# A change to a kernel

A Trainium2 kernel in raw Bass. Each change is traced through the code before it is run; then its result is given, and at the end why.

## The inputs

From the reference program:

~~~python
kernel_name = 'mk_adaln_d4_jaxref_r8_b0ee57'
~~~

The reference program's inputs, by name, type and shape:

~~~text
L0_attn_x: float32 [2, 1024, 128]
L0_attn_in_proj_w: float32 [4, 384, 128]
L0_attn_in_proj_b: float32 [4, 384]
L0_attn_out_proj_w: float32 [4, 128, 128]
L0_attn_out_proj_b: float32 [4, 128]
L0_attn_ffn1_w: float32 [4, 512, 128]
L0_attn_ffn1_b: float32 [4, 512]
L0_attn_ffn2_w: float32 [4, 128, 512]
L0_attn_ffn2_b: float32 [4, 128]
L0_attn_ln1_w: float32 [4, 128]
L0_attn_ln1_b: float32 [4, 128]
L0_attn_ln2_w: float32 [4, 128]
L0_attn_ln2_b: float32 [4, 128]
L0_attn_final_w: float32 [128]
L0_attn_final_b: float32 [128]
L0_ffn_gate_w: float32 [16, 128]
L0_ffn_expert_w: float32 [16, 128, 128]
L0_ffn_expert_b: float32 [16, 128]
L0_c: float32 [2, 128]
L0_wmod: float32 [128, 768]
L1_attn_Wq: float32 [128, 128]
L1_attn_bq: float32 [128]
L1_attn_Wk: float32 [128, 128]
L1_attn_bk: float32 [128]
L1_attn_Wv: float32 [128, 128]
L1_attn_bv: float32 [128]
L1_attn_Wo: float32 [128, 128]
L1_attn_bo: float32 [128]
L1_attn_nrope_freq: float32 [1]
L1_ffn_router_w: float32 [8, 128]
L1_ffn_router_bias: float32 [8]
L1_ffn_sw1: float32 [128, 256]
L1_ffn_sw3: float32 [128, 256]
L1_ffn_sw2: float32 [256, 128]
L1_ffn_ew1: float32 [8, 128, 128]
L1_ffn_ew2: float32 [8, 128, 128]
L1_c: float32 [2, 128]
L1_wmod: float32 [128, 768]
L2_attn_diff: float32 [4, 128, 128]
L2_attn_h_in_proj_w: float32 [512, 128]
L2_attn_h_conv_w: float32 [256, 4]
L2_attn_h_conv_b: float32 [256]
L2_attn_h_x_proj_w: float32 [40, 256]
L2_attn_h_dt_proj_w: float32 [256, 8]
L2_attn_h_dt_proj_b: float32 [256]
L2_attn_h_A_log: float32 [256, 16]
L2_attn_h_D_param: float32 [256]
L2_attn_h_out_proj_w: float32 [128, 256]
L2_attn_d_in_proj_w: float32 [512, 128]
L2_attn_d_conv_w: float32 [256, 4]
L2_attn_d_conv_b: float32 [256]
L2_attn_d_x_proj_w: float32 [40, 256]
L2_attn_d_dt_proj_w: float32 [256, 8]
L2_attn_d_dt_proj_b: float32 [256]
L2_attn_d_A_log: float32 [256, 16]
L2_attn_d_D_param: float32 [256]
L2_attn_d_out_proj_w: float32 [128, 256]
L2_ffn_gate_w: float32 [8, 128]
L2_ffn_gate_b: float32 [8]
L2_ffn_w1: float32 [8, 128, 128]
L2_ffn_b1: float32 [8, 128]
L2_ffn_w2: float32 [8, 128, 128]
L2_ffn_b2: float32 [8, 128]
L2_ffn_w3: float32 [8, 128, 128]
L2_ffn_b3: float32 [8, 128]
L2_c: float32 [2, 128]
L2_wmod: float32 [128, 768]
L3_attn_Wq: float32 [128, 128]
L3_attn_bq: float32 [128]
L3_attn_Wk: float32 [128, 128]
L3_attn_bk: float32 [128]
L3_attn_Wv: float32 [128, 128]
L3_attn_bv: float32 [128]
L3_attn_Wo: float32 [128, 128]
L3_attn_bo: float32 [128]
L3_ffn_router_w1: float32 [128, 128]
L3_ffn_router_w2: float32 [128, 16]
L3_ffn_w1: float32 [16, 128, 256]
L3_ffn_w2: float32 [16, 128, 256]
L3_ffn_w3: float32 [16, 256, 128]
L3_c: float32 [2, 128]
L3_wmod: float32 [128, 768]
~~~

## The kernel

This version passes the check below. Parts that the changes do not touch are left out, as marked.

~~~python
from contextlib import ExitStack, contextmanager
import numpy as np
import concourse.bass as bass
from concourse import mybir
F32 = mybir.dt.float32
BF16 = mybir.dt.bfloat16
U32 = mybir.dt.uint32
ALU = mybir.AluOpType
ACT = mybir.ActivationFunctionType
AX_X = mybir.AxisListType.X
P = 128
B, T = 2, 1024
N = B * T
CH = 512
NCH = N // CH
NBLK = N // P
HEADS, DH = 16, 8
# ... lines 18 to 24 left out
GROUP = 4
NGRP = HEADS // GROUP
# ... lines 27 to 47 left out
def phase(nc, *names):
    with ExitStack() as ctx:
        sems = [ctx.enter_context(nc.semaphore(n)) for n in names]
        with nc.Block(no_gpsimd_drain=True) as block:
            yield (block, *sems)
        numbers = sorted(s.num for s in sems)
        cuts = [i for i in range(1, len(numbers)) if numbers[i] != numbers[i - 1] + 1]
        for a, b in zip([0, *cuts], [*cuts, len(numbers)]):
            nc.all_engine_barrier(sems_to_clear=range(numbers[a], numbers[b - 1] + 1))
def chunk(t, c):
    return t[:, c * CH:(c + 1) * CH]
# ... lines 59 to 63 left out
    def sb(name, shape, dt=F32):
        return ctx.enter_context(sbuf(nc, name, shape, dt))
    M.x = sb("x_T", [P, N])
    M.h = sb("h_T", [P, N])
    M.mean = sb("mean_weights", [P, P])
    M.ident = sb("ident", [P, P])
    M.ones = sb("ones_weights", [P, P])
    M.identb = sb("ident_bf16", [P, P], BF16)
    M.mask_kq = sb("mask_kq", [P, P], BF16)
    M.mask_row = sb("mask_row", [P, T])
    M.eps = sb("eps", [P, 1])
    M.mod = sb("mod", [P, 4, 6, B])
    M.ps = ctx.enter_context(nc.psum_tensor("ps", [P, 8, CH], F32))
# ... lines 77 to 87 left out
        pos = tmp.enter_context(sbuf(nc, "positions", [P, T], F32))
        ang = tmp.enter_context(sbuf(nc, "angle", [P, T], F32))
        half = tmp.enter_context(sbuf(nc, "half_angle", [P, T], F32))
# ... lines 91 to 167 left out
                step(dve.tensor_copy(c(8), rcol("turn")))
# ... lines 169 to 200 left out
class Plan:
# ... lines 202 to 206 left out
        self.NT = len(self.tasks)
        self.kbs = [4 * half + 4 for _, _, half, _ in self.tasks]
        self.slot, self.use = [], []
        seen = [0, 0]
        for _, _, half, _ in self.tasks:
# ... lines 212 to 217 left out
        half = self.tasks[tau][2]
# ... lines 219 to 224 left out
        self.task_first, self.task_end, at = [], [], 0
# ... lines 226 to 235 left out
        half = self.tasks[tau][2]
# ... lines 237 to 252 left out
    def lay_steps(self):
        NQ = 4 * self.layers + 4
        items = [self.side_items(q) for q in range(NQ)]
        at, ready = [0] * NQ, [0.0 if q < 4 else None for q in range(NQ)]
# ... lines 257 to 304 left out
        def add(task=None, t=None, units=(), first=(0, 0), cost=0.0):
# ... lines 306 to 329 left out
        turned = 0
# ... lines 331 to 343 left out
        done = 0.0
# ... lines 345 to 370 left out
        for s, step in enumerate(self.steps):
# ... lines 372 to 409 left out
        self.splits, total, self.split_at = [], 0, {}
# ... lines 411 to 457 left out
    def __init__(self, layers, ffn, rotate, slots, bias_rows, col, weights_at, affine, gain=None, tables=None, loads=()):
        self.layers, self.ffn, self.rotate, self.col = layers, ffn, rotate, col
        self.slots, self.bias_rows = slots, bias_rows
        self.weights_at, self.affine, self.gain, self.tables, self.loads = weights_at, affine, gain, tables, loads
def decoder(nc, M, D, F, W=None):
    SLOTS = F.slots
    plan = Plan(F.layers, F.ffn, F.rotate, SLOTS)
    col = F.col
    steps, tasks = plan.steps, plan.tasks
    S2_BANK, RING, O_BANK, SIDE = 3, 3, 6, 7
    ROWS = 4 * GROUP
    with ExitStack() as tmp:
        def sb(name, shape, dt=F32):
            return tmp.enter_context(sbuf(nc, name, shape, dt))
# ... lines 472 to 480 left out
        turned = sb("max_rows", [3 * ROWS, 2, P], BF16)
# ... lines 482 to 489 left out
        hid = sb("ffn_hidden", [P, 4, CH]) if F.ffn else None
        turn_a = sb("turn_plain", [P, CH]) if F.rotate else None
        turn_b = sb("turn_swapped", [P, CH]) if F.rotate else None
        update = sb("o_update", [P, 2, CH]) if F.gain else None
# ... lines 494 to 632 left out
                def turn(v, tau):
                    pe.wait_ge(max_split, plan.splits[tau])
                    if v >= RING:
                        pe.wait_ge(unit_done, v - RING + 1)
                    pe.matmul(M.ps[0:3 * ROWS, S2_BANK + v % RING, 0:P], m3[:, tau % 2].rearrange("p c r -> p (c r)"),
                              M.identb[:], start=True, stop=True).then_inc(s2_ready, 1)
# ... lines 639 to 840 left out
                def turn(v, tau):
                    act.wait_ge(s2_ready, v + 1)
                    if tau >= 2:
                        half = tasks[tau - 2][2]
                        act.wait_ge(rows_in[half][plan.slot[tau - 2]], 48 * (plan.use[tau - 2] + 1))
                    act.activation(turned[:, tau % 2, :], M.ps[0:3 * ROWS, S2_BANK + v % RING, 0:P],
                                   ACT.Copy).then_inc(unit_done, 1)
# ... lines 848 to 971 left out
def transformer(nc, M, D):
    with ExitStack() as ctx:
        W = ctx.enter_context(sbuf(nc, "l0_weights", [P, 2, L0_WIDTH], F32))
# ... lines 975 to 1017 left out
    def done(ins):
        ins.then_inc(sem, 1)
        count[0] += 1
        eng.wait_ge(sem, count[0])
    return done
class Norm:
    SIGNALS = ("mean_ready", "centred", "squared", "var_ready", "var_saved", "power_set", "rstd_ready", "rstd_spread",
               "scaled", "normed")
    PER = CH // P
    def __init__(self, nc, M, ctx, src, dst, scale, shift, mean_banks=(0, 1), spread_banks=(6, 7, 0, 1)):
        self.M, self.src, self.dst, self.scale_of, self.shift_of = M, src, dst, scale, shift
# ... lines 1029 to 1083 left out
        act.activation(chunk(self.dst, c), chunk(self.sqr, c), ACT.Identity, bias=self.shift_of(c // 2),
                       scale=self.scale_of(c // 2)).then_inc(self.normed, 1)
class Router:
    SIGNALS = ("ids_made", "logits_ready", "shifted", "exped", "chain", "parted", "turned", "gates_in")
    TURN_BANKS = (0, 1, 6, 7)
    def __init__(self, nc, M, D, ctx, E, kind, router, bias=None, full=False, bank=6):
        def sb(name, shape, dt=F32):
            return ctx.enter_context(sbuf(nc, name, shape, dt))
        self.bank = bank
        self.M, self.E, self.kind, self.router, self.bias = M, E, kind, router, bias
        self.lg = sb("logits", [P, NBLK, E])
        self.pr = sb("scores", [P, NBLK, E])
        self.sel = sb("selected", [P, NBLK, E])
        self.one = [sb("first_hot", [P, NBLK, E]), sb("second_hot", [P, NBLK, E])]
        self.stat = sb("row_stat", [P, NBLK])
        self.ok = sb("row_ok", [P, NBLK])
        self.top = sb("top8", [P, NBLK, 8])
        self.idx = sb("top8_at", [P, NBLK, 8], U32)
        self.idxf = sb("top8_at_f", [P, NBLK, 8])
# ... lines 1103 to 1108 left out
        self.rows = sb("spread_rows", [96, 16, P], BF16)
# ... lines 1110 to 1133 left out
        E, lg, pr, sel, one, stat, ok, top = (self.E, self.lg, self.pr, self.sel, self.one, self.stat, self.ok, self.top)
        w, w3 = self.w, self.w3
        done = steps(dve, self.chain)
# ... lines 1137 to 1185 left out
    def turn(self, pe, c):
        if c == 0:
            pe.wait_ge(self.parted, 1)
        for k in range(4):
            blk, at = 4 * c + k, slice(k * P, (k + 1) * P)
            if self.full is not None:
                pe.matmul(self.M.ps[96:96 + self.E, self.TURN_BANKS[c], at], self.w[:, blk, :], self.M.ident[:],
                          start=True, stop=True)
            mm = pe.matmul(self.M.ps[0:96, self.TURN_BANKS[c], at], self.w3[:, blk, :], self.M.identb[:], start=True,
                           stop=True)
        mm.then_inc(self.turned, 1)
# ... lines 1197 to 1203 left out
def moe_l0(nc, M, D):
    E, K, R, AHEAD, SINGLE = 16, 8, 24, 20, 10
# ... lines 1206 to 1208 left out
        def sb(name, shape, dt=F32):
            return ctx.enter_context(sbuf(nc, name, shape, dt))
# ... lines 1211 to 1399 left out
def moe_l1(nc, M, D):
    E, S = 8, 2
    with ExitStack() as ctx:
        def sb(name, shape, dt=F32):
            return ctx.enter_context(sbuf(nc, name, shape, dt))
        up = sb("experts_up", [P, E, P])
        down = sb("experts_down", [P, E, P])
# ... lines 1407 to 1411 left out
        silu = sb("shared_silu", [P, 2, CH])
        hid = sb("expert_hidden", [P, NCH * E, CH])
# ... lines 1414 to 1549 left out
def moe_l2(nc, M, D):
    E, TURN_AT = 8, 12
    with ExitStack() as ctx:
        def sb(name, shape, dt=F32):
            return ctx.enter_context(sbuf(nc, name, shape, dt))
        w = sb("experts", [P, 3, E, P])
        bias = sb("expert_bias", [P, 2, E])
# ... lines 1557 to 1560 left out
        R = 3
# ... lines 1562 to 1566 left out
        with phase(nc, *Norm.SIGNALS, *Router.SIGNALS, "small_in", "weights_in", "up1", "relu1", "up2", "relu2",
                   "spread_ready", "weighed_ready", "down_ready", "added") as (block, *sems):
            norm.attach(sems[:n])
            G.attach(sems[n:n + r])
            small_in, weights_in, up1, relu1, up2, relu2, spread_ready, weighed_ready, down_ready, added = sems[n + r:]
# ... lines 1572 to 1695 left out
def attn_l3(nc, M, D):
    with ExitStack() as ctx:
        W = ctx.enter_context(sbuf(nc, "l3_weights", [P, L3_WIDTH]))
        xpos = ctx.enter_context(sbuf(nc, "xpos", [P, 4, T]))
        def col(l, name):
# ... lines 1701 to 1706 left out
        loads = [(W[:], D["l3_weights"]), (xpos[:].rearrange("p k t -> p (k t)"), D["xpos"])]
# ... lines 1708 to 1718 left out
def attn_l1(nc, M, D):
# ... lines 1720 to 1723 left out
    with ExitStack() as ctx:
        def sb(name, shape, dt=F32):
            return ctx.enter_context(sbuf(nc, name, shape, dt))
        W = sb("l1_weights", [P, L1_WIDTH])
        def col(name):
# ... lines 1729 to 1735 left out
        ones = sb("ones", [P, P], BF16)
        units = [(what, c) for c in range(NCH) for what in range(2)]
        with ExitStack() as tmp:
            plain = tmp.enter_context(sbuf(nc, "plain", [P, 2, CH]))
            turned = tmp.enter_context(sbuf(nc, "turned", [P, 2, CH]))
# ... lines 1741 to 1815 left out
        with ExitStack() as tmp:
# ... lines 1817 to 1841 left out
            with phase(nc, *[f"rows_in{s}" for s in range(NS1)], "s1_ready", "s1_done", "joined", "side_ready", "side_free",
# ... lines 1843 to 1850 left out
                def _(pe):
# ... lines 1852 to 1867 left out
                    def turn(s):
                        side_free_for("turn", s)
                        pe.wait_ge(joined, s + 1)
                        pe.transpose(M.ps[0:H1 * 4, SIDE, 0:P], rowmax[:, s % 2, :], M.ident[:]).then_inc(side_ready, 1)
                    def second(u):
# ... lines 1873 to 1881 left out
                        bank = S2_BANK + 2 * (u % 2)
# ... lines 1883 to 1899 left out
                    def total(s):
# ... lines 1901 to 1933 left out
                def _(act):
# ... lines 1935 to 1939 left out
                    for u in range(NS1 * QB):
# ... lines 1941 to 1945 left out
                        bank = S2_BANK + 2 * (u % 2)
                        act.activation(prob[:, u % PROBS, :, :], M.ps[:, bank:bank + 2, :], ACT.Exp,
                                       scale=DH1 ** -0.5).then_inc(exp_done, 1)
# ... lines 1949 to 2053 left out
DI, NS, TAPS, RANK = 2, 16, 4, 8
# ... lines 2055 to 2059 left out
def mamba(nc, M, D):
    PAD = TAPS - 1
    IN_BANKS = (2, 4, 6, 0)
    with ExitStack() as ctx:
        def sb(name, shape, dt=F32):
            return ctx.enter_context(sbuf(nc, name, shape, dt))
        W = sb("l2_weights", [P, L2_WIDTH])
        def col(name, k=0, w=None):
# ... lines 2068 to 2091 left out
        with ExitStack() as tmp:
# ... lines 2093 to 2098 left out
            with phase(nc, *Norm.SIGNALS, "weights_in", "padded", "in_ready", "copied0", "copied1", "gated", "tap", "silu_done", "dbl_ready",
# ... lines 2100 to 2168 left out
                def _(act):
# ... lines 2170 to 2174 left out
                    def gates(b):
                        for d in range(DI):
                            for c in range(2):
                                act.wait_ge(in_ready, 8 * b + 4 + 2 * d + c + 1)
                                act.activation(chunk(gate[:, d, :], 2 * b + c), M.ps[:, IN_BANKS[DI + d] + c, :],
                                               ACT.Silu).then_inc(gated, 1)
                    def silu(d, b):
                        act.wait_ge(tap, TAPS * (DI * b + d + 1))
                        act.activation(part(u, d, b), part(conv, d, b), ACT.Silu,
                                       bias=col("conv_b", d, 1)).then_inc(silu_done, 1)
                    def dbl_copy(b):
                        for c in range(2):
                            act.wait_ge(dbl_ready, 2 * b + c + 1)
                            act.activation(chunk(dbl, 2 * b + c), M.ps[0:96, 4 + 2 * b + c, :],
                                           ACT.Copy).then_inc(dbl_copied, 1)
                    def biases(d, b, pre):
                        act.wait_ge(step_ready, 4 * b + 2 * d + 2)
                        act.activation(pre[:, d, :], M.ps[:, 2 * d:2 * d + 2, :].rearrange("p a t -> p (a t)"),
                                       ACT.Identity, bias=col("dt_b", d, 1)).then_inc(biased, 1)
# ... lines 2194 to 2209 left out
                    for d in range(DI):
                        act.wait_ge(abs_done, d + 1)
                        act.activation(ex[:, d, :], ex[:, d, :], ACT.Exp, scale=-1.0).then_inc(exp_done, 1)
                    act.activation(negA[:], col("a_log"), ACT.Exp).then_inc(a_ready, 1)
                    act.wait_ge(padded, 1)
                    for d in range(DI):
                        act.wait_ge(exp_done, d + 1)
                        act.activation(part(slope, d, 0), ex[:, d, :], ACT.Identity, bias=minus[:],
                                       scale=0.5).then_inc(slope_ready, 1)
# ... lines 2219 to 2225 left out
                def _(dve):
# ... lines 2227 to 2232 left out
                    def convolve(d, b):
# ... lines 2234 to 2236 left out
                        for k in range(TAPS):
                            at = L2_COLS["conv_w"][0] + d * TAPS + k
# ... lines 2239 to 2267 left out
        with ExitStack() as tmp:
            def tb(name, shape, dt=F32):
                return tmp.enter_context(sbuf(nc, name, shape, dt))
            R, BR = 3, 3
# ... lines 2272 to 2279 left out
            with phase(nc, *[f"b_in{s}" for s in range(BR)], *[f"c_in{s}" for s in range(BR)], "decay_ready", "inflow_ready", "scanned", "read",
                       "summed", "y_ready", "weighted0", "weighted1", "out_ready", "added", "abs_done", "exp_done",
                       "plus", "slope_ready", "log_done", "chain", "delta_ready", "du_ready") as (block, *sems):
                b_in, c_in = sems[:BR], sems[BR:2 * BR]
                (decay_ready, inflow_ready, scanned, read, summed, y_ready, weighted0, weighted1, out_ready,
                 added, abs_done, exp_done, plus, slope_ready, log_done, chain, delta_ready, du_ready) = sems[2 * BR:]
# ... lines 2286 to 2297 left out
                def _(pe):
                    def gather(i):
# ... lines 2300 to 2307 left out
                        mm.then_inc(summed, 1)
# ... lines 2309 to 2321 left out
                def _(act):
                    for i in range(LAST):
# ... lines 2324 to 2329 left out
                        act.activation(M.ps[:, 2 * (i % 2):2 * (i % 2) + 2, :].rearrange("p a t -> p (a t)"),
                                       part(delta, d, b), ACT.Exp,
                                       scale=negA[:, d * NS + n:d * NS + n + 1]).then_inc(decay_ready, 1)
                        if i in (1, 2):
                            act.activation(ex[:, i - 1, :], pre1[:, i - 1, :], ACT.Abs).then_inc(abs_done, 1)
                        elif i in (3, 4):
                            act.wait_ge(abs_done, i - 2)
                            act.activation(ex[:, i - 3, :], ex[:, i - 3, :], ACT.Exp, scale=-1.0).then_inc(exp_done, 1)
                        elif i in (5, 6):
                            act.wait_ge(exp_done, i - 4)
                            act.activation(part(slope, i - 5, 1), ex[:, i - 5, :], ACT.Identity, bias=minus[:],
                                           scale=0.5).then_inc(slope_ready, 1)
# ... lines 2342 to 2369 left out
                def _(dve):
# ... lines 2371 to 2379 left out
                    def read_out(i):
# ... lines 2381 to 2384 left out
                        if i >= R:
                            dve.wait_ge(summed, i - R + 1)
                        dve.tensor_tensor(hc[:, i % R, :], st[:, i % R, :], csb[:, g % BR, :], ALU.mult).then_inc(read, 1)
                    def total(b):
                        for d in range(DI):
                            dve.wait_ge(summed, DI * (NS * (b + 1) - 1) + d + 1)
# ... lines 2391 to 2393 left out
                    for i in range(LAST + 1):
# ... lines 2395 to 2406 left out
                        elif i == HALF + 2:
                            total(0)
                    total(1)
# ... lines 2410 to 2412 left out
                    for c in range(NCH):
                        dve.wait_ge(out_ready, c + 1)
                        dve.scalar_tensor_tensor(chunk(M.x, c), M.ps[:, c, :], M.mod[:, 2, 2, c // 2:c // 2 + 1],
                                                 chunk(M.x, c), ALU.mult, ALU.add)
class ExpertsL3:
    E, F = 16, 2
    def __init__(self, nc, ctx, D):
        self.up = ctx.enter_context(sbuf(nc, "l3_gate_and_value", [P, 2, self.E, self.F, P]))
        self.down = ctx.enter_context(sbuf(nc, "l3_down", [P, self.E, self.F, P]))
        self.loads = [(self.up[:].rearrange("p k e f d -> p (k e f d)"), D["l3_up"]),
                      (self.down[:].rearrange("p e f d -> p (e f d)"), D["l3_down"])]
def moe_l3(nc, M, D, out):
    E, F, CAP = 16, 2, 32
    ROWS = 64
    SEL = E * CAP
# ... lines 2428 to 2477 stand in the diff
                for dst, src in X.loads:
                    sp.dma_start(dst, src).then_inc(experts_in, 16)
                for c in range(NCH):
                    sp.wait_ge(x_ready, c + 1)
                    sp.dma_start(chunk(out, c), chunk(M.x, c)).then_inc(stored, 16)
                sp.wait_ge(stored, 16 * NCH)
            @block.gpsimd
            def _(pool):
                norm.set_power(pool)
                pool.iota(tokid[:], pattern=[[P, QB]], base=0, channel_multiplier=1,
                          allow_small_or_imprecise_dtypes=True).then_inc(made, 1)
                pool.iota(pos[:], pattern=[[1, T]], base=0, channel_multiplier=0,
                          allow_small_or_imprecise_dtypes=True).then_inc(made, 1)
                pool.memset(ones[:], 1.0).then_inc(made, 1)
# ... lines 2492 to 2494 left out
            def _(pe):
                for c in range(NCH):
                    norm.mean(pe, c)
                for c in range(NCH):
                    norm.variance(pe, c)
                for c in range(NCH):
                    norm.spread_back(pe, c)
                pe.wait_ge(router_in, 16)
                for c in range(NCH):
# ... lines 2504 to 2582 stand in the diff
                    norm.square(act, c)
                for c in range(NCH):
                    norm.finish(act, c)
# ... lines 2586 to 2620 stand in the diff
                    norm.save_var(dve, c)
# ... lines 2622 to 2641 stand in the diff
                            diag[:, k, b, :].rearrange("p (e s) -> p e s", s=CAP),
                            vals[:].unsqueeze(1).to_broadcast([ROWS, E, CAP]),
# ... lines 2644 to 2654 stand in the diff
                    if blk == 0:
                        dve.wait_ge(spread_ready, b + 1)
                    if k >= 4:
# ... lines 2658 to 2688 stand in the diff
    _used.clear()
    with ExitStack() as ctx:
        M = Memory()
        for name in ("q_rows", "k_rows"):
            D = {**D, name: nc.dram_tensor(name, (2, 3, DH, NGRP, B, 2, GROUP, CH), BF16, kind="Internal").ap()}
        D = {**D, "sum_rows": nc.dram_tensor("sum_rows", (2, HEADS, CH), F32, kind="Internal").ap()}
        D = {**D, "o_rows": nc.dram_tensor("o_rows", (2, NGRP, P, CH), F32, kind="Internal").ap()}
# ... lines 2696 to 2702 left out
def constants():
    import math
    bf = np.dtype("bfloat16")
    pos = np.arange(T)
    k_aux = np.zeros((9, T), np.float32)
    k_aux[0:3] = (pos // P) * P
    k_aux[3:6] = pos % P
    k_aux[6:9] = -1.0
    base = 2.0 ** (-2.0 ** (-(math.log2(HEADS) - 3)))
    slopes = (base ** np.arange(1, HEADS + 1)).astype(np.float32)
# ... lines 2713 to 2717 left out
    for i, part in enumerate((hi, mid, lo)):
# ... lines 2719 to 2736 left out
    rows = np.repeat(np.arange(DH), NGRP * GROUP)
# ... lines 2738 to 2741 left out
def layout(i):
# ... lines 2743 to 2774 left out
    col = lambda n: i["L3_attn_" + n][:, None]
    wq, wk, wv = (i["L3_attn_" + n].T for n in ("Wq", "Wv", "Wk"))
    a["l3_weights"] = np.concatenate([
        wq[:, perm], wq[:, swap], wk[:, perm], wk[:, swap], wv, np.broadcast_to(i["L3_attn_bk"], (P, P)),
        i["L3_attn_Wo"].T, col("bq")[perm], col("bq")[swap], col("bv")[perm], col("bv")[swap], col("bo")], 1)
# ... lines 2780 to 2783 left out
    bits = [((j >> k) & 1).astype(np.float32)[:, None] for k in range(4)]
    turn = np.where(spatial, 2 * np.pi / (T - 1), 0.0).astype(np.float32)[:, None]
    sign = np.where(spatial, np.where(dim < 48, 1.0, -1.0), 0.0).astype(np.float32)[:, None]
    g = {n: i["L1_attn_" + n] for n in ("Wq", "Wk", "Wv", "Wo", "bq", "bk", "bv", "bo")}
    a["l1_weights"] = np.concatenate([
        g["Wq"], g["Wq"][:, swap1], g["Wk"], g["Wk"][:, swap1], g["Wv"], np.broadcast_to(g["bv"], (P, P)), g["Wo"],
        g["bq"][:, None], g["bq"][swap1, None], g["bk"][:, None], g["bk"][swap1, None], g["bo"][:, None],
        np.broadcast_to(i["L1_attn_nrope_freq"], (P, 1)), *bits, turn, sign], 1)
    m = {n: i["L2_attn_h_" + n] for n in ("in_proj_w", "conv_w", "conv_b", "x_proj_w", "dt_proj_w", "dt_proj_b",
                                          "A_log", "D_param", "out_proj_w")}
    tiles = lambda v: v.reshape(DI, P, -1).transpose(1, 0, 2).reshape(P, -1)
    xproj = np.zeros((DI * P, 96), np.float32)
    xproj[:, 0:RANK] = m["x_proj_w"][0:RANK].T
    xproj[:, 32:32 + NS] = m["x_proj_w"][RANK:RANK + NS].T
    xproj[:, 64:64 + NS] = m["x_proj_w"][RANK + NS:].T
    dtproj = np.zeros((P, DI * P), np.float32)
    dtproj[0:RANK] = m["dt_proj_w"].T
# ... lines 2801 to 2809 stand in the diff
    return {k: np.ascontiguousarray(v) for k, v in a.items()}
def kernel(**inputs):
    import concourse.bacc as bacc
    from concourse.bass_utils import run_bass_kernel_spmd
    nc = bacc.Bacc("TRN2", target_bir_lowering=False, num_devices=1)
    arrays = layout(inputs)
# ... lines 2816 to 2820 left out
    return np.ascontiguousarray(r.results[0]["out"].T).reshape(B, T, P)
~~~

## The check

Each version is built for the chip and then run in the instruction-level simulator with its race detector on. The run must end, and the outputs must be finite and agree with the reference within bounds. A version can fail by a data race, a semaphore race, a deadlock, NaN or inf, wrong values, a read of memory that it has not written, or a refusal by the build. The simulator fills memory that was never written with NaN and refuses most reads of bytes that still belong to an earlier tile. The race detector takes semaphore waits and drains, with what follows from them, as order. Queue order serves between TensorE's matmuls and transposes, except in the row-tile case below; on another engine it does not order a compute instruction's write after an earlier compute instruction's read, whatever the distance. It also counts as data races, when nothing orders them, two engines on one PSUM bank and 32-partition quadrant, reads included; two matmuls from different row tiles of one tiling mode into one bank and quadrant; and two Pool instructions in which different Q7 cores both read or both write the same 16 partitions, the cores being counted from each operand's start partition. A wait on an engine's compute instruction covers its earlier compute instructions. Most reads of SBUF or PSUM bytes last written under another tensor's name are refused, padding included.

## Change 1, to the kernel above

~~~diff
--- before.py
+++ after.py
@@ -2428,50 +2428,62 @@
     EG = P // CAP
     K = E // EG
     NT = B * CAP
-    GE = CH // (F * NT)
+    GE = 2
+    STEPS = E // GE
+    UP = GE * F * NT
+    DOWN = GE * NT
     R1_BANKS = (2, 3, 6, 7)
-    LOGIT_BANK, AT_BANK, WEIGHT_BANK, COL_BANK = 4, 6, 4, 0
+    LOGIT_BANK, SMALL_BANK, AT_BANK = 4, 5, 6
+    UP_BANK, DOWN_BANK, TURN_BANK, OUT_BANKS = 2, 6, 7, (0, 1, 4, 5)
+    MOVED = P
     ROUNDS = CAP // 8
-    ROWS_PER = B * K // (E // GE)
-    LAST_OF = {(b, g): B * ((g * EG + EG - 1) // GE) + b + 1 for b in range(B) for g in range(K)}
     with ExitStack() as ctx:
         def sb(name, shape, dt=F32):
             return ctx.enter_context(sbuf(nc, name, shape, dt))
         X = ExpertsL3(nc, ctx, D)
         norm = Norm(nc, M, ctx, M.x, M.h, lambda b: M.mod[:, 3, 4, b:b + 1], lambda b: M.mod[:, 3, 3, b:b + 1])
-        idxb = sb("chosen_at", [P, B, SEL])
-        wb = sb("chosen_weight", [P, B, SEL])
-        icol = sb("chosen_at_col", [P, B * K])
+        cols = sb("chosen_cols", [P, 2, B * K])
         xtok = sb("h_by_token", [P, NBLK, P])
         tokid = sb("token_ids", [P, QB])
         pos = sb("positions", [P, T])
-        ysel = sb("chosen_out", [P, B, SEL])
-        router = sb("router", [P, P + 32])
+        ysel = sb("chosen_out", [P, K, B, P])
+        router = sb("router", [P, 2 * P])
         r1 = sb("router_hidden", [P, N])
-        pr = sb("probs", [ROWS, T])
-        work = sb("probs_left", [ROWS, T])
-        stat = sb("row_stat", [ROWS, 4])
+        expd = sb("half_exp", [P, CH])
+        work = sb("logits_left", [P, CH])
+        cand = sb("half_top32", [P, 2 * CAP + 1])
+        at = sb("half_top32_at", [P, CAP], U32)
+        stat = sb("row_stat", [P, 8])
+        later = sb("from_second_half", [ROWS, CAP])
+        step = sb("index_step", [ROWS, CAP])
+        idxf = sb("top32_at", [ROWS, CAP])
         top = sb("top32", [ROWS, CAP])
-        idx = sb("top32_at", [ROWS, CAP], U32)
-        idxf = sb("top32_at_f", [ROWS, CAP])
         diag = sb("diagonal", [ROWS, 2, B, SEL])
         ones = sb("ones", [ROWS, P])
         hot = sb("one_hot", [P, 4, SEL])
         xsel = sb("chosen_in", [P, B, E, CAP])
-        silu = sb("silu_gate", [P, 2, CH])
-        hid = sb("hidden", [P, 2, CH])
+        silu = sb("silu_gate", [P, 2, UP])
+        hid = sb("hidden", [P, 2, UP])
         rows = sb("one_hot_rows", [P, B * K, T])
-        yT = sb("chosen_out_rows", [P, B * K, P])
-        with phase(nc, *Norm.SIGNALS, "router_in", "experts_in", "made", "r1_ready", "r1_done", "logits_ready", "max_ready",
-                   "exped", "chain", "diag_ready", "spread_ready", "at_copied", "weight_copied", "cols_ready", "cols_copied",
-                   "xturned", "xturned_copied", "rows_ready", "turned", "turned_copied", "scattered", "hot_ready",
-                   "gathered", "xsel_ready", "gate_ready", "value_ready", "silu_ready", "hidden_ready", "down_ready",
-                   "weighed", "x_ready", "stored") as (block, *sems):
+        yT = sb("chosen_out_rows", [P, K, B, P])
+        own = slice(0, CAP)
+        own_at = slice(CAP, 2 * CAP)
+        moved = M.ps[0:ROWS, SMALL_BANK, MOVED + CAP - 1:MOVED - 1:-1]
+        moved_at = M.ps[0:ROWS, SMALL_BANK, MOVED + 2 * CAP - 1:MOVED + CAP - 1:-1]
+        moved_top = M.ps[0:ROWS, SMALL_BANK, MOVED:MOVED + 1]
+        moved_sum = M.ps[0:ROWS, SMALL_BANK, MOVED + 2 * CAP:MOVED + 2 * CAP + 1]
+        low, exp_own, exp_moved, part_sum, total, scale, half_low = (stat[0:ROWS, k:k + 1] for k in range(7))
+        chosen_sum = stat[0:ROWS, 7:8]
+        with phase(nc, *Norm.SIGNALS, "router_in", "experts_in", "made", "r1_ready", "r1_done", "logits_ready", "low_ready",
+                   "summed", "chain", "moved_ready", "top_ready", "exped", "diag_ready", "spread_ready", "xturned",
+                   "xturned_copied", "hot_ready", "gathered", "xsel_ready", "at_cols", "weight_cols", "cols_copied",
+                   "rows_ready", "gate_ready", "value_ready", "silu_ready", "hidden_ready", "down_ready", "y_saved", "turned",
+                   "turned_copied", "scattered", "x_ready", "stored") as (block, *sems):
             norm.attach(sems[:len(Norm.SIGNALS)])
-            (router_in, experts_in, made, r1_ready, r1_done, logits_ready, max_ready, exped, chain, diag_ready,
-             spread_ready, at_copied, weight_copied, cols_ready, cols_copied, xturned, xturned_copied, rows_ready, turned,
-             turned_copied, scattered, hot_ready, gathered, xsel_ready, gate_ready, value_ready, silu_ready,
-             hidden_ready, down_ready, weighed, x_ready, stored) = sems[len(Norm.SIGNALS):]
+            (router_in, experts_in, made, r1_ready, r1_done, logits_ready, low_ready, summed, chain, moved_ready, top_ready,
+             exped, diag_ready, spread_ready, xturned, xturned_copied, hot_ready, gathered, xsel_ready, at_cols, weight_cols,
+             cols_copied, rows_ready, gate_ready, value_ready, silu_ready, hidden_ready, down_ready, y_saved, turned,
+             turned_copied, scattered, x_ready, stored) = sems[len(Norm.SIGNALS):]
             @block.sync
             def _(sp):
                 sp.dma_start(router[:], D["l3_router"]).then_inc(router_in, 16)
@@ -2504,79 +2516,99 @@
                     pe.wait_ge(norm.normed, c + 1)
                     pe.matmul(M.ps[:, R1_BANKS[c], :], router[:, 0:P], chunk(M.h, c), start=True,
                               stop=True).then_inc(r1_ready, 1)
-                for c in range(NCH):
-                    b = c // 2
-                    pe.wait_ge(r1_done, c + 1)
-                    mm = pe.matmul(M.ps[32 * b:32 * b + 32, LOGIT_BANK + c % 2, :], router[:, P:P + 32], chunk(r1, c),
-                                   start=True, stop=True)
+                for half in range(2):
+                    for b in range(B):
+                        c = 2 * b + half
+                        pe.wait_ge(r1_done, c + 1)
+                        mm = pe.matmul(M.ps[ROWS * half:ROWS * (half + 1), LOGIT_BANK, :],
+                                       router[:, P + ROWS * b:P + ROWS * (b + 1)], chunk(r1, c), start=b == 0,
+                                       stop=b == B - 1)
                 mm.then_inc(logits_ready, 1)
-                pe.wait_ge(chain, 3 * ROUNDS - 2)
+                pe.wait_ge(chain, 3 * ROUNDS - 5)
                 for blk in range(NBLK):
                     mm = pe.transpose(M.ps[:, blk // 4, (blk % 4) * P:(blk % 4 + 1) * P],
                                       M.h[:, blk * P:(blk + 1) * P], M.ident[:])
                     if blk % 4 == 3:
                         mm.then_inc(xturned, 1)
+                pe.wait_ge(summed, 1)
+                pe.wait_ge(chain, 3 * ROUNDS)
+                pe.matmul(M.ps[0:ROWS, SMALL_BANK, MOVED:MOVED + 2 * CAP + 1], M.ident[:, ROWS:P], cand[:], start=True,
+                          stop=True).then_inc(moved_ready, 1)
                 pe.wait_ge(made, 3)
-                for k, bank in enumerate((AT_BANK, WEIGHT_BANK)):
-                    pe.wait_ge(diag_ready, k + 1)
-                    for b in range(B):
-                        pe.matmul(M.ps[:, bank + b, :], ones[:], diag[:, k, b, :], start=True,
-                                  stop=True).then_inc(spread_ready, 1)
+                pe.wait_ge(diag_ready, 1)
+                for b in range(B):
+                    pe.matmul(M.ps[:, AT_BANK + b, :], ones[:], diag[:, 0, b, :], start=True,
+                              stop=True).then_inc(spread_ready, 1)
+                pe.wait_ge(xturned_copied, NBLK // 4)
+                def column(what, k):
+                    b, g = divmod(k, K)
+                    return pe.matmul(M.ps[:, SMALL_BANK, what * B * K + k:what * B * K + k + 1],
+                                     diag[:, what, b, g * P:(g + 1) * P], ones[:, 0:1], start=True, stop=True)
                 for k in range(NBLK):
                     b, blk = divmod(k, QB)
-                    if k == 0:
-                        pe.wait_ge(xturned_copied, NBLK // 4)
                     pe.wait_ge(hot_ready, k + 1)
                     pe.matmul(M.ps[:, b, :], xtok[:, k, :], hot[:, k % 4, :], start=blk == 0,
                               stop=blk == QB - 1).then_inc(gathered, 1)
+                    if k >= NBLK - B * K:
+                        mm = column(0, k - (NBLK - B * K))
+                mm.then_inc(at_cols, 1)
                 pe.wait_ge(xsel_ready, B)
-                pe.wait_ge(weight_copied, B)
-                def down(g):
-                    pe.wait_ge(hidden_ready, g + 1)
-                    if g >= 2:
-                        pe.wait_ge(weighed, B * (g - 1))
+                pe.wait_ge(experts_in, 16 * len(X.loads))
+                def up(s):
+                    if s >= 2:
+                        pe.wait_ge(hidden_ready, s - 1)
+                    for which, ready in ((0, gate_ready), (1, value_ready)):
+                        for k in range(GE):
+                            for f in range(F):
+                                col = which * UP + (k * F + f) * NT
+                                mm = pe.matmul(M.ps[:, UP_BANK + s % 2, col:col + NT], X.up[:, which, s * GE + k, f, :],
+                                               xsel[:, :, s * GE + k, :], start=True, stop=True)
+                        mm.then_inc(ready, 1)
+                def down(s):
+                    pe.wait_ge(hidden_ready, s + 1)
+                    if s >= 4:
+                        pe.wait_ge(y_saved, s - 3)
                     for k in range(GE):
                         for f in range(F):
-                            at = (k * F + f) * NT
-                            mm = pe.matmul(M.ps[:, 6 + g % 2, k * NT:(k + 1) * NT], X.down[:, g * GE + k, f, :],
-                                           hid[:, g % 2, at:at + NT], start=f == 0, stop=f == F - 1)
+                            col = (k * F + f) * NT
+                            mm = pe.matmul(M.ps[:, DOWN_BANK, (s % 4) * DOWN + k * NT:(s % 4) * DOWN + (k + 1) * NT],
+                                           X.down[:, s * GE + k, f, :], hid[:, s % 2, col:col + NT], start=f == 0,
+                                           stop=f == F - 1)
                     mm.then_inc(down_ready, 1)
-                pe.wait_ge(experts_in, 16 * len(X.loads))
-                for g in range(E // GE):
-                    for which, ready in ((0, gate_ready), (1, value_ready)):
-                        if g >= 2:
-                            pe.wait_ge(silu_ready if which == 0 else hidden_ready, g - 1)
-                        for k in range(GE):
-                            for f in range(F):
-                                at = (k * F + f) * NT
-                                mm = pe.matmul(M.ps[:, 2 + 2 * which + g % 2, at:at + NT],
-                                               X.up[:, which, g * GE + k, f, :], xsel[:, :, g * GE + k, :],
-                                               start=True, stop=True)
-                        mm.then_inc(ready, 1)
-                    if g == 0:
-                        pe.wait_ge(at_copied, B)
+                def turn(g):
+                    pe.wait_ge(y_saved, 2 * g + 2)
+                    if g >= 2:
+                        pe.wait_ge(turned_copied, g - 1)
+                    for b in range(B):
+                        col = (g % 2 * B + b) * P
+                        mm = pe.transpose(M.ps[:, TURN_BANK, col:col + P], ysel[:, g, b, :], M.ident[:])
+                    mm.then_inc(turned, 1)
+                def scatter(g):
+                    pe.wait_ge(turned_copied, g + 1)
+                    pe.wait_ge(rows_ready, B * (g + 1))
+                    for c in range(NCH):
+                        b, half = divmod(c, 2)
+                        mm = pe.matmul(M.ps[:, OUT_BANKS[c], :], yT[:, g, b, :],
+                                       rows[:, b * K + g, half * CH:(half + 1) * CH], start=g == 0, stop=g == K - 1)
+                        if g == K - 1:
+                            mm.then_inc(scattered, 1)
+                for s in range(STEPS):
+                    up(s)
+                    if s == 0:
+                        pe.wait_ge(diag_ready, 2)
                         for k in range(B * K):
-                            b, j = divmod(k, K)
-                            mm = pe.matmul(M.ps[:, COL_BANK, k:k + 1], idxb[:, b, j * P:(j + 1) * P], M.ident[:, 0:1],
-                                           start=True, stop=True)
-                        mm.then_inc(cols_ready, 1)
-                    if g:
-                        down(g - 1)
-                down(E // GE - 1)
-                pe.wait_ge(cols_copied, 1)
-                for k in range(B * K):
-                    b, g = divmod(k, K)
-                    pe.wait_ge(weighed, LAST_OF[(b, g)])
-                    pe.transpose(M.ps[:, b, g * P:(g + 1) * P], ysel[:, b, g * P:(g + 1) * P],
-                                 M.ident[:]).then_inc(turned, 1)
-                for c in range(NCH):
-                    b, half = divmod(c, 2)
-                    pe.wait_ge(turned_copied, b + 1)
-                    for g in range(K):
-                        pe.wait_ge(rows_ready, b * K + g + 1)
-                        mm = pe.matmul(M.ps[:, 2 + c, :], yT[:, b * K + g, :],
-                                       rows[:, b * K + g, half * CH:(half + 1) * CH], start=g == 0, stop=g == K - 1)
-                    mm.then_inc(scattered, 1)
+                            mm = column(1, k)
+                        mm.then_inc(weight_cols, 1)
+                    else:
+                        down(s - 1)
+                    if s >= 3 and s % 2:
+                        turn((s - 3) // 2)
+                    elif s >= 4:
+                        scatter((s - 4) // 2)
+                down(STEPS - 1)
+                scatter(K - 2)
+                turn(K - 1)
+                scatter(K - 1)
             @block.scalar
             def _(act):
                 for c in range(NCH):
@@ -2586,35 +2618,49 @@
                 for c in range(NCH):
                     act.wait_ge(r1_ready, c + 1)
                     act.activation(chunk(r1, c), M.ps[:, R1_BANKS[c], :], ACT.Silu).then_inc(r1_done, 1)
-                act.wait_ge(max_ready, 1)
-                act.activation(pr[:], M.ps[0:ROWS, LOGIT_BANK:LOGIT_BANK + 2, :].rearrange("p a t -> p (a t)"), ACT.Exp,
-                               bias=stat[:, 0:1], accum_out=stat[:, 2:3]).then_inc(exped, 1)
+                act.wait_ge(chain, 1)
+                act.activation(stat[:, 6:7], cand[:, 0:1], ACT.Copy, scale=-1.0).then_inc(low_ready, 1)
+                act.wait_ge(low_ready, 1)
+                act.activation(expd[:], M.ps[:, LOGIT_BANK, :], ACT.Exp, bias=stat[:, 6:7],
+                               accum_out=cand[:, 2 * CAP:2 * CAP + 1]).then_inc(summed, 1)
                 for k in range(NBLK // 4):
                     act.wait_ge(xturned, k + 1)
                     act.activation(xtok[:, 4 * k:4 * k + 4, :].rearrange("p n d -> p (n d)"), M.ps[:, k, :],
                                    ACT.Copy).then_inc(xturned_copied, 1)
-                for b in range(B):
-                    act.wait_ge(spread_ready, B + b + 1)
-                    act.activation(wb[:, b, :], M.ps[:, WEIGHT_BANK + b, :], ACT.Copy).then_inc(weight_copied, 1)
+                act.wait_ge(top_ready, 1)
+                act.activation(exp_own, cand[0:ROWS, 0:1], ACT.Exp, bias=low).then_inc(exped, 1)
+                act.activation(exp_moved, moved_top, ACT.Exp, bias=low).then_inc(exped, 1)
+                act.activation(top[:], top[:], ACT.Exp, bias=low, accum_out=chosen_sum).then_inc(exped, 1)
+                act.activation(expd[:, 0:1], pos[:, 0:1], ACT.Silu)
                 for b in range(B):
                     act.wait_ge(gathered, QB * (b + 1))
                     act.activation(xsel[:, b].rearrange("p e s -> p (e s)"), M.ps[:, b, :],
                                    ACT.Copy).then_inc(xsel_ready, 1)
-                for b in range(B):
-                    act.activation(idxb[:, b, :], M.ps[:, AT_BANK + b, :], ACT.Copy).then_inc(at_copied, 1)
-                for g in range(E // GE):
-                    act.wait_ge(gate_ready, g + 1)
-                    if g >= 2:
-                        act.wait_ge(hidden_ready, g - 1)
-                    act.activation(silu[:, g % 2, :], M.ps[:, 2 + g % 2, :], ACT.Silu).then_inc(silu_ready, 1)
-                for b in range(B):
-                    act.wait_ge(turned, K * (b + 1))
-                    act.activation(yT[:, b * K:(b + 1) * K, :].rearrange("p k d -> p (k d)"), M.ps[:, b, :],
+                def save_down(s):
+                    act.wait_ge(down_ready, s + 1)
+                    half = slice((s % 2) * GE * CAP, (s % 2 + 1) * GE * CAP)
+                    act.activation(ysel[:, s // 2, :, half].rearrange("p b (e s) -> p b e s", s=CAP),
+                                   M.ps[:, DOWN_BANK, (s % 4) * DOWN:(s % 4 + 1) * DOWN].rearrange(
+                                       "p (e b s) -> p b e s", b=B, s=CAP), ACT.Copy).then_inc(y_saved, 1)
+                def save_turn(g):
+                    act.wait_ge(turned, g + 1)
+                    act.activation(yT[:, g].rearrange("p b d -> p (b d)"),
+                                   M.ps[:, TURN_BANK, g % 2 * B * P:(g % 2 + 1) * B * P],
                                    ACT.Copy).then_inc(turned_copied, 1)
+                for s in range(STEPS):
+                    act.wait_ge(gate_ready, s + 1)
+                    if s >= 2:
+                        act.wait_ge(hidden_ready, s - 1)
+                    act.activation(silu[:, s % 2, :], M.ps[:, UP_BANK + s % 2, 0:UP], ACT.Silu).then_inc(silu_ready, 1)
+                    if s:
+                        save_down(s - 1)
+                    if s >= 3 and s % 2:
+                        save_turn((s - 3) // 2)
+                save_down(STEPS - 1)
+                save_turn(K - 1)
             @block.vector
             def _(dve):
                 done = steps(dve, chain)
-                logits = M.ps[0:ROWS, LOGIT_BANK:LOGIT_BANK + 2, :].rearrange("p a t -> p (a t)")
                 for c in range(NCH):
                     norm.center(dve, c)
                 for c in range(NCH):
@@ -2622,20 +2668,20 @@
                 for c in range(NCH):
                     norm.scale(dve, c)
                 dve.wait_ge(logits_ready, 1)
-                done(dve.reduce_max(stat[:, 1:2], logits, AX_X))
-                dve.tensor_scalar(stat[:, 0:1], stat[:, 1:2], -1.0, None, ALU.mult).then_inc(max_ready, 1)
-                dve.wait_ge(exped, 1)
-                done(dve.reciprocal(stat[:, 2:3], stat[:, 2:3]))
-                done(dve.tensor_scalar(pr[:], pr[:], stat[:, 2:3], None, ALU.mult))
-                left = pr
+                left = M.ps[:, LOGIT_BANK, :]
                 for r in range(ROUNDS):
                     part = slice(8 * r, 8 * r + 8)
-                    done(dve.max(top[:, part], left[:]))
-                    done(dve.max_index(idx[:, part], top[:, part], left[:]))
+                    done(dve.max(cand[:, part], left))
+                    done(dve.max_index(at[:, part], cand[:, part], left))
                     if r < ROUNDS - 1:
-                        done(dve.match_replace(work[:], top[:, part], left[:], -1.0))
-                        left = work
-                done(dve.tensor_copy(idxf[:], idx[:]))
+                        done(dve.match_replace(work[:], cand[:, part], left, -3.0e38))
+                        left = work[:]
+                done(dve.tensor_copy(cand[:, own_at], at[:]))
+                dve.wait_ge(moved_ready, 1)
+                done(dve.tensor_tensor(later[:], cand[0:ROWS, own], moved, ALU.is_lt))
+                done(dve.scalar_tensor_tensor(step[:], moved_at, float(CH), cand[0:ROWS, own_at], ALU.add, ALU.subtract))
+                done(dve.tensor_tensor(step[:], step[:], later[:], ALU.mult))
+                done(dve.tensor_tensor(idxf[:], step[:], cand[0:ROWS, own_at], ALU.add))
                 def diagonals(k, vals):
                     for b in range(B):
                         ins = dve.tensor_tensor(
@@ -2644,11 +2690,9 @@
                             wide(M.ident[0:ROWS, 32 * b:32 * b + E], CAP), ALU.mult)
                     ins.then_inc(diag_ready, 1)
                 diagonals(0, idxf)
-                done(dve.reduce_sum(stat[:, 3:4], top[:], AX_X))
-                done(dve.tensor_scalar(stat[:, 3:4], stat[:, 3:4], 1e-9, None, ALU.add))
-                done(dve.reciprocal(stat[:, 3:4], stat[:, 3:4]))
-                done(dve.tensor_scalar(top[:], top[:], stat[:, 3:4], None, ALU.mult))
-                diagonals(1, top)
+                done(dve.tensor_tensor(scale, cand[0:ROWS, 0:1], moved_top, ALU.max))
+                done(dve.tensor_scalar(low, scale, -1.0, None, ALU.mult))
+                dve.tensor_tensor(top[:], cand[0:ROWS, own], moved, ALU.max).then_inc(top_ready, 1)
                 dve.wait_ge(made, 3)
                 for k in range(NBLK):
                     b, blk = divmod(k, QB)
@@ -2658,31 +2702,33 @@
                         dve.wait_ge(gathered, k - 3)
                     dve.tensor_scalar(hot[:, k % 4, :], M.ps[:, AT_BANK + b, :], tokid[:, blk:blk + 1], None,
                                       ALU.is_equal).then_inc(hot_ready, 1)
-                dve.wait_ge(weight_copied, B)
-                for g in range(E // GE):
-                    dve.wait_ge(silu_ready, g + 1)
-                    dve.wait_ge(value_ready, g + 1)
-                    if g >= 2:
-                        dve.wait_ge(down_ready, g - 1)
-                    dve.tensor_tensor(hid[:, g % 2, :], silu[:, g % 2, :], M.ps[:, 4 + g % 2, :],
+                dve.wait_ge(exped, 3)
+                done(dve.tensor_tensor(part_sum, moved_sum, exp_moved, ALU.mult))
+                done(dve.scalar_tensor_tensor(total, cand[0:ROWS, 2 * CAP:2 * CAP + 1], exp_own, part_sum, ALU.mult, ALU.add))
+                done(dve.scalar_tensor_tensor(scale, total, 1e-9, chosen_sum, ALU.mult, ALU.add))
+                done(dve.reciprocal(scale, scale))
+                done(dve.tensor_scalar(top[:], top[:], scale, None, ALU.mult))
+                diagonals(1, top)
+                for s in range(STEPS):
+                    dve.wait_ge(silu_ready, s + 1)
+                    dve.wait_ge(value_ready, s + 1)
+                    if s >= 2:
+                        dve.wait_ge(down_ready, s - 1)
+                    dve.tensor_tensor(hid[:, s % 2, :], silu[:, s % 2, :], M.ps[:, UP_BANK + s % 2, UP:2 * UP],
                                       ALU.mult).then_inc(hidden_ready, 1)
-                    if g == 0:
-                        dve.wait_ge(cols_ready, 1)
-                        dve.tensor_copy(icol[:], M.ps[:, COL_BANK, 0:B * K]).then_inc(cols_copied, 1)
+                    if s == 0:
+                        dve.wait_ge(at_cols, 1)
+                        dve.wait_ge(weight_cols, 1)
+                        dve.tensor_copy(cols[:].rearrange("p a k -> p (a k)"),
+                                        M.ps[:, SMALL_BANK, 0:2 * B * K]).then_inc(cols_copied, 1)
                         dve.wait_ge(cols_copied, 1)
-                    for k in range(g * ROWS_PER, (g + 1) * ROWS_PER):
-                        dve.tensor_scalar(rows[:, k, :], pos[:], icol[:, k:k + 1], None,
-                                          ALU.is_equal).then_inc(rows_ready, 1)
-                    dve.wait_ge(down_ready, g + 1)
-                    for b in range(B):
-                        es = slice(g * GE * CAP, (g + 1) * GE * CAP)
-                        src = M.ps[:, 6 + g % 2, 0:GE * NT].rearrange("p (e b s) -> p b e s", b=B, s=CAP)[:, b]
-                        dve.tensor_tensor(ysel[:, b, es].rearrange("p (e s) -> p e s", s=CAP), src,
-                                          wb[:, b, es].rearrange("p (e s) -> p e s", s=CAP),
-                                          ALU.mult).then_inc(weighed, 1)
+                    g, b = divmod(s, B)
+                    k = b * K + g
+                    dve.tensor_scalar(rows[:, k, :], pos[:], cols[:, 0, k:k + 1], cols[:, 1, k:k + 1], ALU.is_equal,
+                                      ALU.mult).then_inc(rows_ready, 1)
                 for c in range(NCH):
                     dve.wait_ge(scattered, c + 1)
-                    dve.scalar_tensor_tensor(chunk(M.x, c), M.ps[:, 2 + c, :], M.mod[:, 3, 5, c // 2:c // 2 + 1],
+                    dve.scalar_tensor_tensor(chunk(M.x, c), M.ps[:, OUT_BANKS[c], :], M.mod[:, 3, 5, c // 2:c // 2 + 1],
                                              chunk(M.x, c), ALU.mult, ALU.add).then_inc(x_ready, 1)
 def program(nc, D, out):
     stages = [transformer, moe_l0, attn_l1, moe_l1, mamba, moe_l2, attn_l3]
@@ -2801,9 +2847,10 @@
     a["l2_weights"] = np.concatenate([
         m["in_proj_w"].T, tiles(xproj), dtproj, tiles(m["out_proj_w"].T), tiles(m["conv_w"]), tiles(m["conv_b"]),
         tiles(m["dt_proj_b"]), tiles(m["A_log"]), tiles(m["D_param"])], 1)
-    rw2 = np.zeros((P, 32), np.float32)
-    rw2[:, 0:16] = i["L3_ffn_router_w2"]
-    a["l3_router"] = np.concatenate([i["L3_ffn_router_w1"], rw2], 1)
+    rw2 = np.zeros((P, B, 64), np.float32)
+    for b in range(B):
+        rw2[:, b, 32 * b:32 * b + 16] = i["L3_ffn_router_w2"]
+    a["l3_router"] = np.concatenate([i["L3_ffn_router_w1"], rw2.reshape(P, -1)], 1)
     byp = lambda w: w.reshape(16, P, -1).transpose(1, 0, 2).reshape(P, -1)
     a["l3_up"] = np.concatenate([byp(i["L3_ffn_w1"]), byp(i["L3_ffn_w2"])], 1)
     a["l3_down"] = i["L3_ffn_w3"].reshape(16, 2, P, P).transpose(2, 0, 1, 3).reshape(P, -1)
~~~

### Trace

1. The hunks, in order.
- Constants: E=16, CAP=32, GE=2, STEPS=8, UP=256, DOWN=128, K=4, NT=64. Banks: logits 4, small 5, index spread 6 and 7, up 2 and 3, down 6, turn 7, out 0, 1, 4, 5.
- Buffers: `cand` [P,65], `at`, `stat` [P,8], `expd`, `later`, `step`, `cols`, and a [P,256] `router`. The `moved` views sit in bank 5, and the semaphore list is new.
- PE: half-split logits in bank 4, a `moved` matmul into bank 5, `column` matmuls into bank 5, then up/down/turn/scatter steps.
- ACT: negated maximum, exp of bank 4 with accumulator, three exps, a dummy Silu, and the save_down/save_turn copies.
- DVE: top-32 per half straight from bank 4, merge, late weight chain, `rows` with two scalars, output from OUT_BANKS.
- Layout: `rw2` [P,2,64], giving a 256-column `l3_router`.

2. Logits. The loop issues half 0 with b=0 then b=1 (c=0, 2), then half 1 (c=1, 3). Outputs are partitions 0:64 and 64:128 of bank 4, with `start=b == 0`. Does the second start clear the first group? The groups lie in different quadrants, and the Trainium skill's "PSUM — Partial Sum Buffer" limits the clear to the quadrants written, so no. The b=0 weights fill output rows 0..15 and the b=1 weights fill 32..47; the rest are zeros, so all 64 rows are written. Router width is 128 + 2*64 = 256, equal to `[P, 2 * P]`. This closes.

3. DVE chain counts. Per round: `max`, `max_index`, `match_replace`. The values are 1, 2, 3 for r=0, 4, 5, 6 for r=1, 7, 8, 9 for r=2, and 10, 11 for r=3. The `tensor_copy` into `own_at` gives 12. PE waits for `3 * ROUNDS - 5` = 7 before the transposes and for 12 = `3 * ROUNDS` before the moved matmul. With `summed` also awaited, all 65 columns of `cand` are written. No count is unreachable.

4. ACT against DVE on bank 4. DVE in round 0:
`done(dve.max(cand[:, part], left))` with `left = M.ps[:, LOGIT_BANK, :]`, raising chain to 1;
`done(dve.max_index(at[:, part], cand[:, part], left))`, reading bank 4, chain 2;
`done(dve.match_replace(work[:], cand[:, part], left, -3.0e38))`, reading bank 4, chain 3. Only then does `left = work[:]` leave PSUM.
ACT: `act.wait_ge(chain, 1)`, the copy into `stat[:, 6:7]`, `act.wait_ge(low_ready, 1)`, then `act.activation(expd[:], M.ps[:, LOGIT_BANK, :], ACT.Exp, ...)`.
Is the Exp ordered after DVE's reads at chain 2 and 3? ACT holds only chain >= 1 and its own `low_ready`. DVE, conversely, does not wait for `summed` or `low_ready` before `max_index`. So neither direction is ordered. Both engines read bank 4 on all four quadrants. The PSUM page of the Trainium skill says that a ScalarE read with a VectorE read on one bank and quadrant raises PSUM_COLLISION, and the check counts reads. The overlap is also possible in time: `max_index` and `match_replace` each walk 512 elements from PSUM, while ACT has no wait on either before starting its own 512-element read. This is a data race.

5. Merge. `moved` spans columns 159 down to 128 and `moved_at` 191 down to 160; `moved_top` is column 128 and `moved_sum` is 192. The maximum of a descending list against a reversed descending list keeps the top 32 of both halves. `step` = (moved_at + 512 - own_at) * later, and adding own_at gives the right index. Each DVE instruction has at most one PSUM tensor input. The values close.

6. Bank 5 against the columns. After `top_ready`, ACT runs `act.activation(exp_moved, moved_top, ACT.Exp, bias=low)`, reading bank 5, partitions 0..63. PE at k=8 of the gather loop issues `column(0, 0)` into bank 5, all partitions. What does PE hold then? It holds `hot_ready` 9, `xturned_copied` 4 and `spread_ready`'s inputs. The hot loop waits for `gathered`, which PE raises itself, and never for `exped`. So no wait orders ACT's read before the PE write. In time ACT is probably far ahead, but the detector goes by order: a second, less likely collision.

7. DVE's late read. After the hot loop DVE waits `exped` 3 and runs `done(dve.tensor_tensor(part_sum, moved_sum, exp_moved, ALU.mult))`, reading bank 5. PE, released by `hot_ready` 16, issues the last gather and `column(0, 7)` into bank 5. DVE does not wait for `at_cols` until s=0 of the steps loop. The last column write and this read are unordered in the same bank and quadrants. The `column` outputs are columns 0..15, so the bytes at 192 survive, but the bank rule is still broken.

8. Column matmul starts. Each `start=True` clears bits over bank 5 without touching data, and nothing accumulates there, so the sixteen columns keep their values. `column(1, k)` follows `diag_ready` 2, raised by `diagonals(1, top)` after the moved reads. This closes.

9. Up and down steps. At s=0 the up matmuls write bank 2, columns 0..511, half gate and half value. Does ACT's silu read overlap the value matmuls? `gate_ready` is raised on the last gate matmul of the step, and PE then writes the value part of the same bank 2 while ACT, holding only `gate_ready` 1, reads `M.ps[:, UP_BANK + s % 2, 0:UP]`. The value matmuls wait for nothing between. Bank 2 on all quadrants is written by PE and read by ACT with no order: another collision, repeated every step.

10. Down bank 6: s=1 calls `down(0)` at columns 0..127, raising `down_ready` 1; ACT's `save_down(0)` reads bank 6. PE goes on to `up(2)`, then `down(1)` at columns 128..255 after `hidden_ready` 2, with `y_saved` needed only from s=4. ACT's read of bank 6 for step 0 is not ordered before `down(1)`, so the same rule is hit again. Turn bank 7 has the same form: `turn(1)` waits only for `y_saved` 4. ACT raises that after `save_down(3)`, which follows `save_turn(0)` on ACT, so this one closes.

11. Deadlock check. At s=3 `turn(0)` needs `y_saved` 2. ACT gives it at its s=2 iteration from `down_ready` 2, raised by PE at s=2. `scatter(0)` at s=4 needs `turned_copied` 1 and `rows_ready` 2, which DVE gives after s=1. The first `rows` needs `weight_cols`, raised by PE at s=0 after `diag_ready` 2. No cycle appears. The last `scatter(3)` needs `rows_ready` 8, given at s=7.

12. Weighing. The arithmetic and the counts hold. The earliest fault is step 4, ScalarE's Exp and VectorE's `max_index`/`match_replace` on bank 4 with only chain >= 1 between them. Steps 9, 10, 7 and 6 follow with further unordered same-bank pairs. The forecast is a data race by PSUM bank conflict.

Verdict before the run: it fails with a data race (chance of passing: 3 in 100).

### Result

The version failed with a data race.

~~~text
PsumBankConflict: PSUM bank conflict (core 0): Activation READ(ps) and the earlier DVE READ(ps) both use PSUM bank 4, partitions 0-31, and nothing orders them: the earlier instruction is DVE instruction #4233 and engine Activation is only synchronized with DVE instructions through #4232.
Prior Instruction I-31506 : DVE MaxIndex wait:S[chain]>=1 out=[dt.uint32@sb_half_top32_at_1_set:[[32, 128], [1, 8]]] in=[dt.float32@sb_half_top32_1_set:[[65, 128], [1, 8]], dt.float32@ps_set+2048:[[4096, 128], [1, 512]]]  update:S[chain]++1
Current Instruction I-31413 : ACT Activation wait:S[low_ready]>=1 out=[dt.float32@sb_half_exp_1_set:[[512, 128], [1, 512]], dt.float32@sb_half_top32_1_set+64:[[65, 128], [1, 1]]] in=[dt.float32@ps_set+2048:[[4096, 128], [1, 512]], dt.float32@sb_row_stat_4_set+6:[[8, 128], [1, 1]], 1, 0] func=ActivationFunctionType.Exp  update:S[summed]++1
~~~

## Trying a fix

Step 4. DVE #4233 is round 0's MaxIndex, the second chain increment; Activation's Exp read of bank 4 holds DVE only through #4232, the Max. It needs chain 3. Steps 6, 7, 9, 10 are mended too, and ACT waits for `made` before the dummy Silu's read of `pos`.

~~~diff
--- before.py
+++ after.py
@@ -2550,7 +2550,4 @@
                     pe.matmul(M.ps[:, b, :], xtok[:, k, :], hot[:, k % 4, :], start=blk == 0,
                               stop=blk == QB - 1).then_inc(gathered, 1)
-                    if k >= NBLK - B * K:
-                        mm = column(0, k - (NBLK - B * K))
-                mm.then_inc(at_cols, 1)
                 pe.wait_ge(xsel_ready, B)
                 pe.wait_ge(experts_in, 16 * len(X.loads))
@@ -2567,6 +2564,6 @@
                 def down(s):
                     pe.wait_ge(hidden_ready, s + 1)
-                    if s >= 4:
-                        pe.wait_ge(y_saved, s - 3)
+                    if s:
+                        pe.wait_ge(y_saved, s)
                     for k in range(GE):
                         for f in range(F):
@@ -2598,4 +2595,7 @@
                         pe.wait_ge(diag_ready, 2)
                         for k in range(B * K):
+                            mm = column(0, k)
+                        mm.then_inc(at_cols, 1)
+                        for k in range(B * K):
                             mm = column(1, k)
                         mm.then_inc(weight_cols, 1)
@@ -2619,5 +2619,5 @@
                     act.wait_ge(r1_ready, c + 1)
                     act.activation(chunk(r1, c), M.ps[:, R1_BANKS[c], :], ACT.Silu).then_inc(r1_done, 1)
-                act.wait_ge(chain, 1)
+                act.wait_ge(chain, 3)
                 act.activation(stat[:, 6:7], cand[:, 0:1], ACT.Copy, scale=-1.0).then_inc(low_ready, 1)
                 act.wait_ge(low_ready, 1)
@@ -2632,4 +2632,5 @@
                 act.activation(exp_moved, moved_top, ACT.Exp, bias=low).then_inc(exped, 1)
                 act.activation(top[:], top[:], ACT.Exp, bias=low, accum_out=chosen_sum).then_inc(exped, 1)
+                act.wait_ge(made, 3)
                 act.activation(expd[:, 0:1], pos[:, 0:1], ACT.Silu)
                 for b in range(B):
@@ -2650,4 +2651,5 @@
                 for s in range(STEPS):
                     act.wait_ge(gate_ready, s + 1)
+                    act.wait_ge(value_ready, s + 1)
                     if s >= 2:
                         act.wait_ge(hidden_ready, s - 1)
~~~

Chain 3 covers DVE's three reads of bank 4. Both column sets follow `diag_ready` 2, hence `exped` 3 and the read of `moved_sum`. Silu waits for the value matmuls, and `down(s)` for save s-1, which ACT issues after silu(s), already fed by up(s), so no cycle forms. All buffer sizes stay. The remaining risk is an unnoticed bank pair or semaphore race, or an error in the numbers that the early stop hid. Chance of passing: 84 in 100.

The patched version passed the check.

The run confirms that the patched version passes; it was not run on a chip. The patch cures the bank 4 pair, but `chain` 3 also holds back the negating copy, which needs only 1. It gives up column matmuls among the last gathers, the gate's Silu beside the value matmuls, and `down` beside the previous save. No run tested a hunk alone, so the need for `made` is unproven; ACT's `gate_ready` wait is now redundant.

## Why change 1 failed

Two engines may not use one PSUM bank and quadrant unordered, reads included; the check and the Trainium skill's "PSUM — Partial Sum Buffer" agree. Before the change, the top-32 search read `pr` in SBUF, and DVE signalled `max_ready` after its logits read, then waited for `exped`. A chip would be harmed if the reads overlap: that page reports PSUM_COLLISION, status 1004 and mostly wrong data.

The trace in hindsight. Step 4 decided it, with the right pair, counts and rule. The first run settles only the bank 4 doubt, since it stopped there. Steps 6, 7, 9 and 10 named further unordered pairs, not run on their own. By the code each holds, and the patched version orders them: both column sets follow `diag_ready` 2, which DVE raises after `exped` 3 and its read of `moved_sum`; ACT's Silu waits for `value_ready`; and `down(s)` waits for `y_saved` s. The trace did not take up the dummy Silu's read of `pos`, before which ACT has no printed wait on `made`.

To carry over. When a chain of reads is moved from an SBUF copy onto a PSUM bank that another engine also reads, check that every PSUM read of the chain is ordered against the other engine's access, before or after it. If the other engine is to come after, its wait must cover the chain's last PSUM read, not just the first, because two reads of one bank and quadrant also collide.
